# A change to a kernel

A Trainium2 kernel in raw Bass. Each change is traced through the code before it is run; then its result is given, and at the end why.

## The inputs

The reference program's inputs, by name, type and shape:

~~~text
x: float32 [8, 512, 256]
ctx_1024: float32 [8, 512, 256]
mask_Bx1xSxS2_ik1: int32 [8, 1, 512, 512]
mask_Bx1x1xS2_ff0: float32 [8, 1, 1, 512]
L0_xattn_Wv: float32 [256, 256]
L0_xattn_bv: float32 [256]
L0_xattn_Wk: float32 [256, 256]
L0_xattn_bk: float32 [256]
L0_xattn_Wq: float32 [256, 256]
L0_xattn_bq: float32 [256]
L0_xattn_Wo: float32 [256, 256]
L0_xattn_bo: float32 [256]
L0_ffn_W_router: float32 [256, 4]
L0_ffn_W1: float32 [4, 256, 1024]
L0_ffn_b1: float32 [4, 1024]
L0_ffn_Wo: float32 [1024, 256]
L0_ffn_bo: float32 [256]
L0_ffn_ln_gamma: float32 [256]
L0_ffn_ln_beta: float32 [256]
L1_xattn_ln_g: float32 [256]
L1_xattn_ln_b: float32 [256]
L1_xattn_w_in: float32 [1024, 256]
L1_xattn_wp_w1: float32 [128, 256]
L1_xattn_wp_b1: float32 [128]
L1_xattn_wp_ln_g: float32 [128]
L1_xattn_wp_ln_b: float32 [128]
L1_xattn_wp_w2: float32 [3, 128]
L1_xattn_wp_b2: float32 [3]
L1_xattn_w_out: float32 [256, 1024]
L1_xattn_b_out: float32 [256]
L1_ffn_gate_w: float32 [16, 256]
L1_ffn_up_w: float32 [16, 1024, 256]
L1_ffn_up_b: float32 [16, 1024]
L1_ffn_gw: float32 [16, 1024, 256]
L1_ffn_gb: float32 [16, 1024]
L1_ffn_down_w: float32 [16, 256, 1024]
L1_ffn_down_b: float32 [16, 256]
L1_ffn_sh_gate_w: float32 [512, 256]
L1_ffn_sh_up_w: float32 [512, 256]
L1_ffn_sh_down_w: float32 [256, 512]
L2_xattn_Wq: float32 [256, 256]
L2_xattn_bq: float32 [256]
L2_xattn_Wk: float32 [256, 256]
L2_xattn_bk: float32 [256]
L2_xattn_Wv: float32 [256, 256]
L2_xattn_bv: float32 [256]
L2_xattn_Wo: float32 [256, 256]
L2_xattn_bo: float32 [256]
L2_ffn_w1: float32 [256, 1024]
L2_ffn_b1: float32 [1024]
L2_ffn_w2: float32 [1024, 256]
L2_ffn_b2: float32 [256]
L3_xattn_Wq: float32 [256, 256]
L3_xattn_bq: float32 [256]
L3_xattn_Wkv: float32 [256, 512]
L3_xattn_bkv: float32 [512]
L3_xattn_Wp: float32 [256, 256]
L3_xattn_bp: float32 [256]
L3_ffn_Wg: float32 [256, 8]
L3_ffn_We: float32 [8, 256, 256]
L3_ffn_be: float32 [8, 256]
~~~

## The kernel

This version passes the check below. Parts that the changes do not touch are left out, as marked.

~~~python
from contextlib import ExitStack, contextmanager
import concourse.bass as bass
from concourse import mybir
from concourse.alu_op_type import AluOpType as ALU
ACT = mybir.ActivationFunctionType
F32 = mybir.dt.float32
BF16 = mybir.dt.bfloat16
F32R = mybir.dt.float32r
I32 = mybir.dt.int32
U32 = mybir.dt.uint32
AX_X = mybir.AxisListType.X
P = 128
B = 8
S = 512
D = 256
N_TOK = B * S
TB = S // P
NT = N_TOK // P
KD = D // P
# ... lines 20 to 23 left out
def batch_loop(nc, count, sems, build_body):
    with nc.Fori(0, count) as b:
        with nc.Block() as block:
            build_body(block, b)
        for s in sems:
            nc.sync.sem_clear(s)
        nc.all_engine_barrier()
# ... lines 31 to 34 left out
        def sem(name):
            taken.append(held.enter_context(nc.semaphore(prefix + name)))
            return taken[-1]
# ... lines 38 to 41 left out
def chained(eng, sem, base=0):
    count = [0]
# ... lines 44 to 47 left out
    link.count = lambda: count[0]
# ... lines 49 to 52 left out
        def _(sp):
            for tile, src in loads:
                sp.dma_start(tile, src).then_inc(done, 16)
            sp.wait_ge(done, 16 * len(loads))
# ... lines 57 to 60 left out
    sem = ctx.enter_context(stage_semaphores(nc, prefix))
# ... lines 62 to 71 left out
    f.sems = [f.var_ready, f.std_ready, f.xn_ready, f.xT_in_psum, f.xT_ready]
# ... lines 73 to 75 left out
        last = nc.vector.bn_stats(f.stats[:, t, :], tile_of(t))
    link(last)
    for t in range(TB):
        last = nc.vector.bn_aggr(f.meanvar[:, t, :], f.stats[:, t, :])
    link(last)
    nc.vector.tensor_scalar(f.var[:], f.meanvar[:, :, 1], eps, None, ALU.add).then_inc(f.var_ready, 1)
def ln_apply(nc, dve, link, f, tile_of, done=1):
# ... lines 83 to 99 left out
        sem = ctx.enter_context(stage_semaphores(nc, prefix + "ls_"))
# ... lines 101 to 108 left out
            def _(sp):
                for n, (src, _, _) in enumerate(items):
                    if n >= 2:
                        sp.wait_ge(low_done, n - 1)
                    sp.dma_start(part(n), src).then_inc(loaded[n % 2], 16)
            @block.scalar
            def _(act):
                for n, (_, high, _) in enumerate(items):
                    act.wait_ge(loaded[n % 2], 16 * (n // 2 + 1))
                    nc.scalar.copy(high, part(n)).then_inc(high_done, 1)
            @block.vector
            def _(dve):
                for n, (_, high, low) in enumerate(items):
                    dve.wait_ge(high_done, n + 1)
                    nc.vector.tensor_tensor(low, part(n), high.bitcast(F32), ALU.subtract).then_inc(low_done, 1)
                dve.wait_ge(low_done, len(items))
# ... lines 125 to 128 left out
        last = nc.tensor.matmul(out, wl, xh, start=False, stop=stop and n == len(pairs) - 1, **kw)
# ... lines 130 to 136 left out
    def __init__(self, nc, ctx, G, prefix, psT, buffers=2):
        sb = lambda n, s, d=F32: ctx.enter_context(nc.sbuf_tensor(prefix + n, s, d))
        sem = ctx.enter_context(stage_semaphores(nc, prefix + "f_"))
        self.nc, self.G, self.psT = nc, G, psT
# ... lines 141 to 150 left out
    def vector_norm(self, dve, n, b, first=False):
# ... lines 152 to 180 left out
    def tensor_turn(self, pe, n, first=False):
# ... lines 182 to 188 left out
    def parts(self, s, k, cols=slice(0, S)):
# ... lines 190 to 197 left out
        sem = ctx.enter_context(stage_semaphores(nc, "m3_"))
# ... lines 199 to 207 left out
        mx, z, rz = sb("mx", [P, TB]), sb("z", [P, TB]), sb("rz", [P, TB])
# ... lines 209 to 213 left out
        loaded, lower_set, set_up = sem("loaded"), sem("lower_set"), sem("set_up")
        logits_ready, shifted, exp_ready, y_ready, y_used, chain = (
            sem(n) for n in ("logits_ready", "shifted", "exp_ready", "y_ready", "y_used", "chain"))
# ... lines 217 to 295 left out
    sem = ctx.enter_context(stage_semaphores(nc, prefix + "bp_"))
    whole, high, rest = sb("bp_whole", [2, n]), sb("bp_high", [2, n], F32R), sb("bp_rest", [2, n])
    loaded, step = sem("loaded"), sem("step")
    with nc.Block() as block:
        @block.sync
        def _(sp):
            sp.dma_start(whole[:], vector.rearrange("(a n) -> a n", a=1).partition_broadcast(2)).then_inc(loaded, 16)
# ... lines 303 to 315 left out
        def _(pool):
            nc.gpsimd.memset(lower[:], 1.0).then_inc(lower_set, 1)
            pool.wait_ge(lower_set, 1)
            nc.gpsimd.affine_select(out=lower[:], in_=lower[:], compare_op=ALU.is_gt, fill=0.0, base=0,
                                    pattern=[[1, E], [-1, E]], channel_multiplier=0).then_inc(lower_set, 1)
            pool.wait_ge(lower_set, 2)
# ... lines 322 to 326 left out
        last = nc.vector.tensor_tensor(eq[:, t], rows, cols, ALU.is_equal)
    link(last)
    for t in range(TB):
        last = nc.vector.tensor_tensor(eq[:, t], eq[:, t], lower[:], ALU.mult)
# ... lines 331 to 333 left out
def moe_top1(nc, A, G):
    E, F = 4, 1024
    MF = F // P
    LOW_ROW = 32
    ROWS = LOW_ROW + E
    with ExitStack() as ctx:
        sb = lambda n, s, d=F32: ctx.enter_context(nc.sbuf_tensor("m0_" + n, s, d))
        psum = lambda n, s, d=F32: ctx.enter_context(nc.psum_tensor("m0_" + n, s, d))
        sem = ctx.enter_context(stage_semaphores(nc, "m0_"))
# ... lines 343 to 366 left out
        loaded, consts_set, set_up = sem("loaded"), sem("consts_set"), sem("set_up")
# ... lines 368 to 370 left out
        h_free, parts_free, y_taken, y_stats_done, y_stats_seen, y_var_ready, y_std_ready, chain, tail_chain = (
            sem(n) for n in ("h_free", "parts_free", "y_taken", "y_stats_done", "y_stats_seen", "y_var_ready", "y_std_ready",
                             "chain", "tail_chain"))
# ... lines 374 to 401 left out
            def _(pool):
                ones = y[0:E, 0].rearrange("p t d -> p (t d)")[:, 0:E * P].rearrange("p (e q) -> p e q", e=E)
                nc.gpsimd.memset(ones, 0.0).then_inc(consts_set, 1)
                pool.wait_ge(consts_set, 3)
                nc.gpsimd.affine_select(out=ones, in_=ones, compare_op=ALU.not_equal, fill=1.0, base=0,
                                        pattern=[[-1, E], [0, P]], channel_multiplier=1).then_inc(consts_set, 1)
# ... lines 408 to 588 left out
def pwl_ffn(nc, A, G):
    F = 1024
# ... lines 591 to 595 left out
    with ExitStack() as ctx:
        sb = lambda n, s, d=F32: ctx.enter_context(nc.sbuf_tensor("p2_" + n, s, d))
        psum = lambda n, s, d=F32: ctx.enter_context(nc.psum_tensor("p2_" + n, s, d))
        sem = ctx.enter_context(stage_semaphores(nc, "p2_"))
# ... lines 600 to 605 left out
        b1, b2, ones2 = sb("b1", [2, F], F32R), sb("b2", [2, D], F32R), sb("ones2", [2, S], F32R)
# ... lines 607 to 624 left out
            def _(dve):
                for tile, value in ((rounder, ROUNDER), (unrounder, -ROUNDER / Q), (knot0, -ROUNDER * KNOT),
                                    (knot1, KNOT - ROUNDER * KNOT)):
                    nc.vector.memset(tile[:], value).then_inc(consts_set, 1)
                dve.wait_ge(consts_set, 4)
        with nc.Block() as block:
            @block.tensor
            def _(pe):
                def hidden(number, m, s):
# ... lines 634 to 661 left out
            def _(act):
                act.sem_inc(psH_free, AHEAD)
                act.sem_inc(y_free, 1)
                def steps(number, m):
# ... lines 666 to 702 left out
            def _(pool):
                def fall(number, m):
                    pool.wait_ge(g_ready, number + 1)
                    pool.wait_ge(t_ready, number + 1)
                    nc.gpsimd.tensor_tensor(drop[:, m % 2, :], g0[:, m % 2, :], g1[:, m % 2, :], ALU.subtract).then_inc(drop_ready, 1)
                fall(0, 0)
                batches(pool, lambda b, u: [fall(b * MF + m + 1, (m + 1) % MF) for m in range(MF)])
# ... lines 710 to 753 left out
H = 16
DH = D // H
VW = DH + 1
VP = 32
# ... lines 758 to 772 stand in the diff
        sem = ctx.enter_context(stage_semaphores(nc, nm))
        psT, psK, psQ = psum("psT", [P, KD, S]), psum("psK", [P, KD, S]), psum("psQ", [P, KD, S])
        psV = psum("psV", [P, TB, D])
        f = Front(nc, ctx, G, nm, psT)
# ... lines 777 to 780 left out
        V = sb("V", [P, 2, TB, H, VP])
        kf, qf, rest_k, rest_q = (sb(n, [P, KD, S]) for n in ("kf", "qf", "rest_k", "rest_q"))
        kp, qp = sb("kp", [P, 2, 3, KD, S], BF16), sb("qp", [P, 2, 3, KD, S], BF16)
        loaded, set_up = sem("loaded"), sem("set_up")
        cT_loaded, v_stored, k_stored, q_stored = ([sem(n + "0"), sem(n + "1")] for n in ("cT_loaded", "v_stored", "k_stored", "q_stored"))
# ... lines 786 to 794 left out
            def _(sp):
                for tile, src in ((bq[:], w.bq), (bk[:], w.bk), (bv[:], bcast_row(w.bv))):
                    sp.dma_start(tile, src).then_inc(loaded, 16)
                sp.wait_ge(loaded, 48)
# ... lines 799 to 808 left out
        def rounds(eng, step):
# ... lines 810 to 812 left out
        with nc.Block() as block:
            @block.sync
            def _(sp):
                sp.dma_start(cT[:, 0], ctxT[:, :, 0:S]).then_inc(cT_loaded[0], 16)
                def store_parts(third, parts, dram, stored, b, u):
# ... lines 818 to 824 stand in the diff
                    sp.dma_start(cT[:, 1 - u], ctxT[:, :, bass.ds(((b + 1) % B) * S, S)]).then_inc(cT_loaded[1 - u], 16)
                    sp.wait_ge(v_taken, b + 2)
                    sp.sem_inc(seen, 1)
                    sp.dma_start(v_dram[bass.ds(b, 1)].rearrange("a t p c -> p (a t) c"), V[:, u].rearrange("p t h v -> p t (h v)")
                                 ).then_inc(v_stored[u], 16)
                    store_parts(k_third, kp, k_dram, k_stored, b, u)
                    store_parts(q_third, qp, q_dram, q_stored, b, u)
# ... lines 832 to 839 stand in the diff
                f.tensor_turn(pe, 0, first=True)
                def project(out, n, moving):
                    wh, wl = parts_of[n]
# ... lines 843 to 846 left out
                def step(b, u, i):
# ... lines 848 to 859 left out
                    project(psQ, "wq", lambda k: f.parts(u, k)).then_inc(q_in_psum, 1)
                    f.tensor_turn(pe, b + 1)
                rounds(pe, step)
            @block.scalar
            def _(act):
# ... lines 865 to 878 stand in the diff
                    last.then_inc(first, 1)
                f.scalar_roots(act, 0)
                context_high(0, 1)
# ... lines 882 to 894 left out
            def _(dve):
# ... lines 896 to 921 left out
                rounds(dve, step)
def attention(nc, A, G, nm, w, q_scale, hidden=None, added=None):
    mask_row = STACK
# ... lines 925 to 934 stand in the diff
        sb = lambda n, s, d=F32: ctx.enter_context(nc.sbuf_tensor(nm + n, s, d))
        psum = lambda n, s, d=F32: ctx.enter_context(nc.psum_tensor(nm + n, s, d))
        sem = ctx.enter_context(stage_semaphores(nc, nm))
        wo, bo = sb("wo", [P, KD, D]), sb("bo", [P, D])
        qs, ks = sb("qs", [P, PAIR, H, S], BF16), sb("ks", [P, PAIR, H, S], BF16)
        V = sb("V", [P, PAIR, TB, H, VP])
        mx = sb("mx", [P, PAIR, NG, GH, TB])
        nmx, nrest = sb("nmx", [P, TB, GH]), sb("nrest", [P, TB, GH])
        nparts = sb("nparts", [P, TB, 3, GH], BF16)
        npartsT = sb("npartsT", [3 * GH, S], BF16)
        pT = sb("pT", [P, 2, TB, S])
        oh = sb("oh", [P, GH, P])
        rden, oraw, on = sb("rden", [P, GH, TB]), sb("oraw", [P, GH, TB, VW]), sb("on", [P, TB, D])
        oT = sb("oT", [P, KD, S])
        psA = psum("psA", [P, 2, 2, S])
        psS = psum("psS", [P, 2, S])
        psO = psum("psO", [P, GH, P])
        psX = psum("psX", [P, S])
        loaded, set_up = sem("loaded"), sem("set_up")
        group_loaded = [[sem(f"group_loaded{p}{g}") for g in range(NG)] for p in range(PAIR)]
        max_stored = [[sem(f"max_stored{p}{g}") for g in range(NG)] for p in range(PAIR)]
        v_loaded = [sem("v_loaded0"), sem("v_loaded1")]
        a_ready, a_used, max_ready, s_ready, exp_done, head_done, pv_done, o_copied, oh_ready, on_ready = (
            sem(n) for n in ("a_ready", "a_used", "max_ready", "s_ready", "exp_done", "head_done", "pv_done", "o_copied",
# ... lines 959 to 977 stand in the diff
                         v_dram[bass.ds(b, 1)].rearrange("a t p c -> p (a t) c")).then_inc(v_loaded[par], 16)
        if added is not None:
            madd, mparts, mrest = sb("madd", [B, S]), sb("mparts", [B, 3, S], BF16), sb("mrest", [B, S])
            with nc.Block() as block:
                @block.sync
                def _(sp):
                    sp.dma_start(madd[:], added.rearrange("b x y s -> b (x y s)")).then_inc(loaded, 16)
                    sp.wait_ge(set_up, 1)
                    for i in range(3):
                        sp.dma_start(added_dram[i].rearrange("(b s) -> b s", b=B), mparts[:, i, :]).then_inc(loaded, 16)
                    sp.wait_ge(loaded, 16 * 6)
                @block.vector
                def _(dve):
                    link = chained(dve, chain)
                    dve.wait_ge(loaded, 16 * 3)
                    split_parts(nc, link, madd[:], [mparts[:, i, :] for i in range(3)], mrest[:]).then_inc(set_up, 1)
# ... lines 994 to 996 left out
        if hidden is not None:
            mask, maskT, score = hidden
            m_int = sb("m_int", [P, TB, S], I32)
            hide_q, hide_k = sb("hide_q", [P, PAIR, TB, S], BF16), sb("hide_k", [P, PAIR, TB, S], BF16)
# ... lines 1001 to 1004 left out
            score_bias = sb("score_bias", [P, 1])
            mask4 = mask.rearrange("b x (t p) s -> b p (x t) s", p=P)
            maskT4 = maskT.rearrange("b (t p) s -> b p t s", p=P)
        def load_mask(sp, which, b):
            sp.dma_start(m_int[:], which[bass.ds(b, 1)].rearrange("a p t s -> p (a t) s")).then_inc(mask_loaded, 16)
        def mask_by_query(link, par):
            link(nc.gpsimd.tensor_scalar(hide_q[:, par], m_int[:], 0.0, HIDDEN, ALU.is_equal, ALU.mult))
            return least_maximum(link, par)
        def least_maximum(link, par):
            src, n = hide_q[:, par], S // 2
            while n:
                link(nc.gpsimd.tensor_tensor(lower_half[:, :, 0:n], src[:, :, 0:n], src[:, :, n:2 * n], ALU.add))
                src, n = lower_half, n // 2
            link(nc.gpsimd.tensor_scalar(least[:, par], lower_half[:, :, 0], 0.0, HIDDEN, ALU.is_equal, ALU.mult))
            return nc.gpsimd.tensor_scalar(least[:, par], least[:, par], score, None, ALU.add)
        def mask_by_key(link, par):
            link(nc.gpsimd.tensor_scalar(is_hidden[:], m_int[:], 0.0, None, ALU.is_equal))
# ... lines 1022 to 1073 stand in the diff
                    last.then_inc(bias_added, 1)
# ... lines 1075 to 1087 stand in the diff
                    u, h = t // H, t % H
# ... lines 1089 to 1095 stand in the diff
                        q = 2 * half + j
                        last = nc.tensor.matmul(psA[:, n % 2, j, :], qs[0:max_row, par, h, q * P:(q + 1) * P],
                                                ks[0:max_row, par, h, :], start=True, stop=True)
                    last.then_inc(a_ready, 1)
                def exp_scores(t, kt):
# ... lines 1101 to 1126 stand in the diff
                        last.then_inc(pv_done, 1)
                def use_psX(what, n, k):
                    if k > 0:
                        pe.wait_ge(x_free, k)
# ... lines 1131 to 1142 stand in the diff
                        for q in range(TB):
                            last = nc.tensor.transpose(xb[0:3 * GH, q * P:(q + 1) * P], nparts[:, q, :, :], G.identb[:])
                    elif what == "heads":
                        pe.wait_ge(oh_ready, n + 1)
# ... lines 1147 to 1173 left out
            def _(act):
                for t in range(steps):
                    for what, n, k in at(t - 1, "sums", "max", "turn"):
                        act.wait_ge(x_full, k + 1)
                        if what == "sums":
                            nc.scalar.copy(usum[:, n % TB], psX[:, 0:H * VW].rearrange("p (h v) -> p h v", h=H)).then_inc(x_free, 1)
                        elif what == "turn":
                            e = nc.scalar.copy(oT[:, n % KD, :], psX[:])
                            e.then_inc(x_free, 1)
                            act.wait_ge(x_free, k + 1)
                            act.sem_inc(oT_ready, 1)
# ... lines 1185 to 1207 stand in the diff
                        if g > 0:
                            act.wait_ge(x_full, count[("heads", g - 1)] + 1)
                        nc.scalar.copy(oh[:], psO[:]).then_inc(o_copied, 1)
                        act.wait_ge(o_copied, g + 1)
                        act.sem_inc(oh_ready, 1)
                    if t < n_heads:
                        for kt in range(TB):
                            n = TB * t + kt
                            act.wait_ge(s_ready, n + 1)
                            if t >= 2 and kt == 0:
                                act.wait_ge(pv_done, t - 1)
# ... lines 1219 to 1227 stand in the diff
                def split_maxima(n):
                    par, g = a_par(n // NG), n % NG
                    if hidden is not None:
# ... lines 1231 to 1236 left out
                def take_output(n, k):
                    u, g = n // NG, n % NG
                    heads = slice(g * GH, (g + 1) * GH)
# ... lines 1240 to 1250 left out
                    nc.vector.tensor_tensor(on[:].rearrange("p q (h d) -> p h q d", h=H)[:, heads], oraw[:, :, :, 0:DH],
                                            rden[:].unsqueeze(3).to_broadcast([P, GH, TB, DH]), ALU.mult).then_inc(on_ready, 1)
                def add_out(n, k):
                    u, r = n // 2, n % 2
                    dve.wait_ge(bias_added, u + 1)
                    dve.wait_ge(x_full, k + 1)
                    tiles = G.X[:, bass.ds((first + u) * TB + 2 * r, 2), :]
# ... lines 1258 to 1263 stand in the diff
                    for what, n, k in at(t - 1, "heads", "out"):
                        (take_output if what == "heads" else add_out)(n, k)
# ... lines 1266 to 1273 stand in the diff
                            if hidden is None:
                                nc.vector.tensor_reduce(mx[:, par, h // GH, h % GH, 2 * half:2 * half + 2], psA[:, n % 2], AX_X,
                                                        ALU.max).then_inc(a_used, 1)
                            else:
# ... lines 1278 to 1282 left out
                                last.then_inc(a_used, 1)
                                dve.wait_ge(a_used, n + 1)
                        if h % GH == GH - 1:
# ... lines 1286 to 1331 stand in the diff
                for par in range(PAIR):
                    sp.wait_ge(v_loaded[par], (B // PAIR + 1) * 16)
                    for g in range(NG):
                        sp.wait_ge(group_loaded[par][g], (B // PAIR + 1) * 16 * LOADS)
                        sp.wait_ge(max_stored[par][g], (B // PAIR + 1 - par) * 48)
# ... lines 1337 to 1340 left out
def attention0(nc, A, G):
    w = AttentionWeights(*(A["L0_xattn_" + n] for n in ("Wq", "Wk", "Wv", "Wo", "bq", "bk", "bv", "bo")))
    scale = 1.0 / D**0.5
# ... lines 1344 to 1353 left out
LD = 128
# ... lines 1355 to 1359 left out
        sem = ctx.enter_context(stage_semaphores(nc, "l1_"))
# ... lines 1361 to 1372 left out
def cosine_sums(nc, A, G, z_dram, gsum):
    with ExitStack() as ctx:
        sb = lambda n, s, d=F32: ctx.enter_context(nc.sbuf_tensor("l1s_" + n, s, d))
        psum = lambda n, s, d=F32: ctx.enter_context(nc.psum_tensor("l1s_" + n, s, d))
        sem = ctx.enter_context(stage_semaphores(nc, "l1s_"))
# ... lines 1378 to 1383 left out
        loaded, set_up, cx_loaded = sem("loaded"), sem("set_up"), sem("cx_loaded")
        zq_ready, zk_ready, zT_in_psum, zT_ready = sem("zq_ready"), sem("zk_ready"), sem("zT_in_psum"), sem("zT_ready")
        sums_ready, z_stored, chain = sem("sums_ready"), sem("z_stored"), sem("chain")
        sems = [*f.sems, cx_loaded, zq_ready, zk_ready, zT_in_psum, zT_ready, sums_ready, z_stored, chain]
# ... lines 1388 to 1390 left out
            def _(dve):
                nc.vector.memset(gsum[:], 0.0).then_inc(set_up, 1)
                nc.vector.memset(ones[:], 1.0).then_inc(set_up, 1)
                dve.wait_ge(set_up, 2)
        ctx_rows = A["ctx_1024"].rearrange("b (t p) d -> b p t d", p=P)
        def body(block, b):
            cols = bass.ds(b * S, S)
            @block.sync
            def _(sp):
                sp.dma_start(cx[:], ctx_rows[bass.ds(b, 1)].rearrange("a p t d -> p (a t) d")).then_inc(cx_loaded, 16)
                for i in range(2):
                    sp.wait_ge(zT_ready, i + 1)
                    sp.dma_start(z_dram[i].rearrange("(k p) t -> p k t", p=P)[:, :, cols], zT[:, i]).then_inc(z_stored, 16)
                sp.wait_ge(z_stored, 32)
# ... lines 1405 to 1420 left out
            def _(act):
                for i in range(3):
                    ln_roots(nc, act, f, done=i + 1)
                for i in range(2):
                    act.wait_ge(zT_in_psum, i + 1)
                    nc.scalar.copy(zT[:, i], psT[:, i]).then_inc(zT_ready, 1)
# ... lines 1427 to 1455 left out
def cosine_weights(nc, A, G, win, gsum, coef, wwh):
    with ExitStack() as ctx:
        sb = lambda n, s, d=F32: ctx.enter_context(nc.sbuf_tensor("l1w_" + n, s, d))
        psum = lambda n, s, d=F32: ctx.enter_context(nc.psum_tensor("l1w_" + n, s, d))
        sem = ctx.enter_context(stage_semaphores(nc, "l1w_"))
# ... lines 1461 to 1465 left out
        w2, b2 = sb("w2", [LD, 3]), sb("b2", [LH, 3])
        norm, score, decorr = sb("norm", [LH, 1]), sb("score", [LH, 1]), sb("decorr", [LH, 1])
# ... lines 1468 to 1470 left out
        lo, mx, ex, z, rz, w = (sb(n, s) for n, s in (("lo", [LH, 3]), ("mx", [LH, 1]), ("ex", [LH, 3]), ("z", [LH, 1]),
                                                      ("rz", [LH, 1]), ("w", [LH, 3])))
# ... lines 1473 to 1477 left out
        loaded, step, chain = sem("loaded"), sem("step"), sem("chain")
# ... lines 1479 to 1574 left out
def cosine_apply(nc, A, G, z_dram, win, wout, bout, coef, wwh):
    KW = LD + 1
    with ExitStack() as ctx:
        sb = lambda n, s, d=F32: ctx.enter_context(nc.sbuf_tensor("l1a_" + n, s, d))
        psum = lambda n, s, d=F32: ctx.enter_context(nc.psum_tensor("l1a_" + n, s, d))
        sem = ctx.enter_context(stage_semaphores(nc, "l1a_"))
# ... lines 1581 to 1594 left out
        chain, set_up = sem("chain"), sem("set_up")
        sems = [*z_loaded, f_in_psum, f_taken, nsq_ready, norm_ready, kh_ready, qh_ready, kv_in_psum, kv_ready, g_in_psum,
                g_taken, gm_in_psum, gm_ready, q_in_psum, q_taken, ratioT_in_psum, ratioT_ready, y_ready, y_taken, chain]
        with nc.Block() as block:
            @block.vector
            def _(dve):
                nc.vector.memset(rm[:], 0.0).then_inc(set_up, 1)
                dve.wait_ge(set_up, 1)
# ... lines 1603 to 1606 left out
            def _(sp):
                for i in range(2):
                    sp.dma_start(zT[:, i], z_dram[i].rearrange("(k p) t -> p k t", p=P)[:, :, bass.ds(b * S, S)]
                                 ).then_inc(z_loaded[i], 16)
                for i in range(2):
                    sp.wait_ge(z_loaded[i], 16)
# ... lines 1613 to 1734 left out
CE = 16
# ... lines 1736 to 1739 left out
SB = 4
# ... lines 1741 to 1753 left out
def shared_expert(nc, A, G, rows_dram, sT_dram, x_dram):
    MF = SHF // P
    with ExitStack() as ctx:
        sb = lambda n, s, d=F32: ctx.enter_context(nc.sbuf_tensor("sh_" + n, s, d))
        psum = lambda n, s, d=F32: ctx.enter_context(nc.psum_tensor("sh_" + n, s, d))
        sem = ctx.enter_context(stage_semaphores(nc, "sh_"))
# ... lines 1760 to 1766 left out
        score, scoreT = sb("score", [P, TB, CE]), sb("scoreT", [CE, S])
# ... lines 1768 to 1900 left out
        sem = ctx.enter_context(stage_semaphores(nc, "ch_"))
# ... lines 1902 to 1904 left out
        count = sb("count", [P, 1])
# ... lines 1906 to 1917 left out
        psC, psS, psI = psum("psC", [P, S]), psum("psS", [P, NT, CE]), psum("psI", [P, CE, 2 * SB])
        loaded, iotas, set_up, chain = sem("loaded"), sem("iotas"), sem("set_up"), sem("chain")
# ... lines 1920 to 1923 left out
            def _(sp):
                chunks = sT_dram.rearrange("e (c s) -> c e s", s=S)
                for c in range(CHUNKS):
                    sp.dma_start(s128[c * CE:(c + 1) * CE, :], chunks[c]).then_inc(loaded, 16)
                sp.dma_start(s16[:], sT_dram).then_inc(loaded, 16)
                sp.wait_ge(loaded, 16 * (CHUNKS + 1))
            @block.gpsimd
            def _(pool):
                nc.gpsimd.iota(same_i[:], [[-1, P]], base=P, channel_multiplier=1).then_inc(iotas, 1)
                nc.gpsimd.iota(iota_i[:], [[1, P]], base=0, channel_multiplier=0).then_inc(iotas, 1)
                nc.gpsimd.iota(part_i[:], [[0, 1]], base=0, channel_multiplier=1).then_inc(iotas, 1)
                pool.wait_ge(iotas, 3)
# ... lines 1936 to 1963 left out
            def _(pe):
                for n in range(PASS):
                    pe.wait_ge(counted, n + 1)
                    nc.tensor.matmul(psC[:, 0:1], same[:], count[:], start=True, stop=True).then_inc(summed, 1)
# ... lines 1968 to 1995 left out
            def _(pe):
                nc.tensor.matmul(psI[:].rearrange("p e j -> p (e j)"), zeros[:], zeros[:], start=True, stop=True)
                pe.wait_ge(slot_ready, 1)
                for c in range(NT):
                    last = nc.tensor.transpose(psS[:, c, :], rank[:, c * P:(c + 1) * P], G.ident[0:CE, 0:CE])
                last.then_inc(slotT_ready, 1)
# ... lines 2002 to 2006 left out
            def _(dve):
                for n in range(ROUND):
                    if n >= 2:
                        dve.wait_ge(hot_used, n - 1)
                    where = slot_p[:, bass.ds(i * ROUND + n, 1), :].rearrange("p a e -> p (a e)").unsqueeze(2).to_broadcast([P, CE, P])
                    nc.vector.tensor_tensor(hot_p[:, n % 2], where, iota_p[:].unsqueeze(1).to_broadcast([P, CE, P]),
                                            ALU.is_equal).then_inc(hot_ready, 1)
# ... lines 2014 to 2024 left out
            def _(dve):
                nc.vector.tensor_scalar(token[:], psI[:, :, SB:], float(P), None, ALU.mult).then_inc(index_ready, 1)
                dve.wait_ge(index_ready, 1)
                nc.vector.tensor_tensor(index[:], token[:], psI[:, :, 0:SB], ALU.add).then_inc(index_ready, 1)
                dve.wait_ge(index_ready, 2)
# ... lines 2030 to 2037 left out
        sem = ctx.enter_context(stage_semaphores(nc, "ex_"))
# ... lines 2039 to 2054 left out
        gathered, added = G.gathered, G.added
# ... lines 2056 to 2253 left out
        sem = lambda n: ctx.enter_context(nc.semaphore(n))
        G = Shared()
        G.X = sb("X", [P, NT, D])
        G.ident = sb("ident", [P, P])
        G.identb = sb("identb", [P, P], BF16)
        G.gathered, G.added = [sem("gathered0"), sem("gathered1")], sem("added")
        x_loaded, ident_set, stored = sem("x_loaded"), sem("ident_set"), sem("stored")
# ... lines 2261 to 2264 left out
            def _(sp):
                sp.dma_start(G.X[:], x_dram).then_inc(x_loaded, 16)
                sp.wait_ge(x_loaded, 16)
# ... lines 2268 to 2280 left out
            def _(sp):
                sp.dma_start(out_dram, G.X[:]).then_inc(stored, 16)
                sp.wait_ge(stored, 16)
# ... lines 2284 to 2315 left out
~~~

## The check

Each version is built for the chip and then run in the instruction-level simulator with its race detector on. The run must end, and the outputs must be finite and agree with the reference within bounds. A version can fail by a data race, a semaphore race, a deadlock, NaN or inf, wrong values, a read of memory that it has not written, or a refusal by the build. The simulator fills memory that was never written with NaN and refuses most reads of bytes that still belong to an earlier tile.

## Change 1, to the kernel above

~~~diff
--- before.py
+++ after.py
@@ -758,15 +758,18 @@
 GH = 4
 NG = H // GH
 HIDDEN = -1e30
-Q_PARTS = (0, 0, 1, 1, 0, 2)
-K_PARTS = (0, 1, 0, 1, 2, 0)
+Q_PARTS = (0, 0, 0, 1, 1, 2)
+K_PARTS = (0, 1, 2, 0, 1, 0)
+RUNS = ((0, 3), (3, 2), (5, 1))
 STACK = len(Q_PARTS) * DH
+TWO_ONES = 1.0 + 127.0 / 2**16
 def split_parts(nc, link, src, parts, rest):
     link(nc.vector.tensor_copy(parts[0], src))
     link(nc.vector.tensor_tensor(rest, src, parts[0], ALU.subtract))
     link(nc.vector.tensor_copy(parts[1], rest))
     return nc.vector.tensor_tensor(parts[2], rest, parts[1], ALU.subtract)
 def attention_projections(nc, A, G, nm, q_dram, k_dram, v_dram, w, q_scale):
+    STORES = 3 * KD * 16
     with ExitStack() as ctx:
         sb = lambda n, s, d=F32: ctx.enter_context(nc.sbuf_tensor(nm + n, s, d))
         psum = lambda n, s, d=F32: ctx.enter_context(nc.psum_tensor(nm + n, s, d))
@@ -818,7 +821,9 @@
                     sp.wait_ge(third, b + 1)
                     sp.sem_inc(seen, 1)
                     for n in range(3):
-                        sp.dma_start(dram[n].rearrange("(k p) t -> p k t", p=P)[:, :, bass.ds(b * S, S)], parts[:, u, n]).then_inc(stored[u], 16)
+                        for k in range(KD):
+                            heads = dram[n, bass.ds(b, 1), :, k * P // DH:(k + 1) * P // DH, :]
+                            sp.dma_start(heads.rearrange("a d h t -> (a h) d t"), parts[:, u, n, k, :]).then_inc(stored[u], 16)
                 def step(b, u, i):
                     sp.wait_ge(cT_low, b + 1)
                     sp.sem_inc(seen, 1)
@@ -832,8 +837,8 @@
                 rounds(sp, step)
                 for u in range(2):
                     sp.wait_ge(v_stored[u], (B // 2 + 1) * 16)
-                    sp.wait_ge(k_stored[u], (B // 2 + 1) * 48)
-                    sp.wait_ge(q_stored[u], (B // 2 + 1) * 48)
+                    sp.wait_ge(k_stored[u], (B // 2 + 1) * STORES)
+                    sp.wait_ge(q_stored[u], (B // 2 + 1) * STORES)
                     sp.wait_ge(cT_loaded[u], (B // 2 + 1 - u) * 16)
             @block.tensor
             def _(pe):
@@ -865,14 +870,14 @@
                 act.sem_inc(k_first, 1)
                 act.sem_inc(q_first, 1)
                 for u in range(2):
-                    act.sem_inc(k_stored[u], 48)
-                    act.sem_inc(q_stored[u], 48)
+                    act.sem_inc(k_stored[u], STORES)
+                    act.sem_inc(q_stored[u], STORES)
                 def context_high(u, n):
                     act.wait_ge(cT_loaded[u], n * 16)
                     nc.scalar.copy(cT_h[:, u], cT[:, u]).then_inc(cT_high, 1)
                 def first_part(in_psum, stored, ps, whole, parts, bias, scale, first, b, u, i):
                     act.wait_ge(in_psum, b + 1)
-                    act.wait_ge(stored[u], i * 48 + 48)
+                    act.wait_ge(stored[u], i * STORES + STORES)
                     for m in range(KD):
                         nc.scalar.activation(whole[:, m, :], ps[:, m, :], ACT.Identity, bias=bias[:, m:m + 1], scale=scale)
                         last = nc.scalar.activation(parts[:, u, 0, m, :], ps[:, m, :], ACT.Identity, bias=bias[:, m:m + 1], scale=scale)
@@ -925,10 +930,11 @@
     max_row = STACK + (3 if added is not None else 0)
     ROWS = max_row + 3
     PAIR = 2
-    LOADS = 2 * len(Q_PARTS) + (added is not None)
+    LONG = 4
+    LOADS = 2 * len(RUNS) + (added is not None)
     with ExitStack() as ctx:
-        q_dram = nc.dram_tensor(nm + "q_parts", [3, D, N_TOK], BF16).ap()
-        k_dram = nc.dram_tensor(nm + "k_parts", [3, D, N_TOK], BF16).ap()
+        q_dram = nc.dram_tensor(nm + "q_parts", [3, B, DH, H, S], BF16).ap()
+        k_dram = nc.dram_tensor(nm + "k_parts", [3, B, DH, H, S], BF16).ap()
         v_dram = nc.dram_tensor(nm + "v", [B, TB, P, H * VP], F32).ap()
         added_dram = nc.dram_tensor(nm + "added_parts", [3, N_TOK], BF16).ap()
         attention_projections(nc, A, G, nm + "p_", q_dram, k_dram, v_dram, w, q_scale)
@@ -959,19 +965,22 @@
                              "oh_ready", "on_ready"))
         x_full, x_free, oT_ready, bias_added, chain, e0_ready = (
             sem(n) for n in ("x_full", "x_free", "oT_ready", "bias_added", "chain", "e0_ready"))
+        turned_out = sem("turned_out")
         mask_loaded, mask_done, pool_chain = sem("mask_loaded"), sem("mask_done"), sem("pool_chain")
         sems = [a_ready, a_used, max_ready, s_ready, exp_done, head_done, pv_done, o_copied, oh_ready, on_ready, x_full,
-                x_free, oT_ready, bias_added, chain, e0_ready, mask_loaded, mask_done, pool_chain]
+                x_free, oT_ready, bias_added, chain, e0_ready, turned_out, mask_loaded, mask_done, pool_chain]
         load_weights(nc, [(wo[:], w.Wo.rearrange("(k p) d -> p k d", p=P)), (bo[:], bcast_row(w.bo))], loaded)
-        def load_group(sp, par, g, b):
-            heads = slice(g * GH, (g + 1) * GH)
-            for stack, dram, which in ((qs, q_dram, Q_PARTS), (ks, k_dram, K_PARTS)):
-                for r, part in enumerate(which):
-                    src = dram[part, g * GH * DH:(g + 1) * GH * DH, :].rearrange("(h d) t -> d h t", d=DH)
-                    sp.dma_start(stack[r * DH:(r + 1) * DH, par, heads, :], src[:, :, bass.ds(b * S, S)]
+        def load_stacks(sp, par, g, count, b):
+            heads = slice(g * GH, (g + count) * GH)
+            for first, run in RUNS:
+                part = Q_PARTS[first]
+                for stack, src in ((qs, q_dram[part:part + 1, bass.ds(b, 1), :, heads, :].rearrange("r a d h t -> r (a d) (h t)")
+                                    .to_broadcast([run, DH, count * GH * S])),
+                                   (ks, k_dram[0:run, bass.ds(b, 1), :, heads, :].rearrange("r a d h t -> r (a d) (h t)"))):
+                    sp.dma_start(stack[first * DH:(first + run) * DH, par, heads, :].rearrange("p h t -> p (h t)"), src
                                  ).then_inc(group_loaded[par][g], 16)
             if added is not None:
-                src = added_dram[:, bass.ds(b * S, S)].unsqueeze(1).to_broadcast([3, GH, S])
+                src = added_dram[:, bass.ds(b * S, S)].unsqueeze(1).to_broadcast([3, count * GH, S])
                 sp.dma_start(ks[mask_row:mask_row + 3, par, heads, :], src).then_inc(group_loaded[par][g], 16)
         def load_values(sp, par, b):
             sp.dma_start(V[:, par].rearrange("p t h v -> p t (h v)"),
@@ -1022,52 +1031,89 @@
             return nc.gpsimd.tensor_scalar(hide_k[:, par], is_hidden[:], HIDDEN, None, ALU.mult)
         def uses_of(body):
             found = []
-            for g in range(NG * (PAIR if body else 1)):
+            for g in range(NG * (LONG if body else 1)):
                 found.append((4 * g + 4, "max", g))
                 if body:
                     found.append((4 * g + 5, "heads", g))
             if body:
-                for u in range(PAIR):
+                for u in range(LONG):
                     if hidden is not None:
                         found += [(H * u + 1 + q, "sums", TB * u + q) for q in range(TB)]
                     found += [(H * u + 18 + k, "turn", KD * u + k) for k in range(KD)]
                     found += [(H * u + 22 + r, "out", 2 * u + r) for r in range(2)]
             return sorted(found)
         def program(block, i, body):
-            uses = uses_of(body)
-            count = {(what, n): k for k, (_, what, n) in enumerate(uses)}
-            n_heads = H * (PAIR if body else 1)
-            steps = max(s for s, _, _ in uses) + 2
-            first = i * PAIR
+            steps_of_psX = uses_of(body)
+            count = {(what, n): k for k, (_, what, n) in enumerate(steps_of_psX)}
+            n_heads = H * (LONG if body else 1)
+            steps = max(s for s, _, _ in steps_of_psX) + 2
+            first = i * LONG
             def a_par(u):
-                return (1 - u) if body else 0
+                return (u + 1) % PAIR if body else 0
+            def uses(u):
+                return i * (LONG // PAIR) + u // PAIR + 1 if body else 1
             def at(step, *whats):
-                return [(what, n, k) for k, (s, what, n) in enumerate(uses) if s == step and what in whats]
+                return [(what, n, k) for k, (s, what, n) in enumerate(steps_of_psX) if s == step and what in whats]
+            def store_maxima(sp, par, g, n):
+                sp.wait_ge(turned_out, n + 1)
+                for r in range(3):
+                    sp.dma_start(qs[max_row + r:max_row + r + 1, par, g * GH:(g + 1) * GH, :],
+                                 npartsT[r * GH:(r + 1) * GH, :]).then_inc(max_stored[par][g], 16)
             @block.sync
             def _(sp):
                 if not body:
+                    if added is not None:
+                        sp.wait_ge(set_up, 2)
+                    for par in range(PAIR):
+                        load_stacks(sp, par, 0, NG, par)
+                        if hidden is not None and par == 0:
+                            load_mask(sp, mask4, 0)
+                        load_values(sp, par, par)
+                    for par in range(PAIR):
+                        sp.wait_ge(group_loaded[par][0], 16 * LOADS)
+                        for g in range(1, NG):
+                            sp.sem_inc(group_loaded[par][g], 16 * LOADS)
+                        if hidden is not None:
+                            sp.wait_ge(mask_done, par + 1)
+                            load_mask(sp, (maskT4, mask4)[par], par)
+                    for g in range(NG):
+                        store_maxima(sp, 0, g, g)
+                    for g in range(NG):
+                        sp.wait_ge(max_stored[0][g], 48)
                     return
                 if hidden is not None:
                     load_mask(sp, maskT4, (first + 1) % B)
-                for u in range(PAIR):
+                for u in range(LONG):
                     b2 = (first + u + 2) % B
                     for g in range(NG):
                         sp.wait_ge(head_done, u * H + (g + 1) * GH)
-                        load_group(sp, u, g, b2)
+                        load_stacks(sp, u % PAIR, g, 1, b2)
                         if hidden is not None and g == 0:
                             sp.wait_ge(mask_done, 2 * u + 1)
                             load_mask(sp, mask4, b2)
-                        if hidden is not None and g == 2 and u == 0:
+                        if hidden is not None and g == 2 and u < LONG - 1:
                             sp.wait_ge(mask_done, 2 * u + 2)
                             load_mask(sp, maskT4, b2)
+                        store_maxima(sp, a_par(u), g, u * NG + g)
                     sp.wait_ge(pv_done, (u + 1) * H)
-                    load_values(sp, u, b2)
+                    load_values(sp, u % PAIR, b2)
             @block.gpsimd
             def _(pool):
+                link = chained(pool, pool_chain)
                 if not body:
+                    nc.gpsimd.memset(ks[STACK:P].bitcast(F32), TWO_ONES).then_inc(set_up, 1)
+                    pool.wait_ge(set_up, 1)
+                    if hidden is not None:
+                        nc.gpsimd.memset(score_bias[:], score)
+                        pool.wait_ge(mask_loaded, 16)
+                        mask_by_query(link, 0).then_inc(mask_done, 1)
+                        pool.wait_ge(mask_loaded, 32)
+                        mask_by_key(link, 0).then_inc(mask_done, 1)
+                        pool.wait_ge(mask_loaded, 48)
+                        mask_by_query(link, 1).then_inc(mask_done, 1)
+                        pool.wait_ge(mask_done, 3)
                     return
-                link = chained(pool, pool_chain)
-                for u in range(PAIR):
+                for u in range(LONG):
                     for t in range(TB):
                         tile = G.X[:, (first + u) * TB + t, :]
                         last = nc.gpsimd.tensor_tensor(tile, tile, bo[:], ALU.add)
@@ -1075,13 +1121,13 @@
                     if hidden is not None:
                         pool.wait_ge(mask_loaded, 16 * (2 * u + 1))
                         pool.wait_ge(x_free, count[("sums", TB * u + TB - 1)] + 1)
-                        mask_by_key(link, 1 - u).then_inc(mask_done, 1)
+                        mask_by_key(link, a_par(u)).then_inc(mask_done, 1)
                         pool.wait_ge(mask_loaded, 16 * (2 * u + 2))
-                        if u == 1:
-                            pool.wait_ge(a_used, 2 * H)
-                        mask_by_query(link, u).then_inc(mask_done, 1)
+                        if u > 0:
+                            pool.wait_ge(a_used, 2 * H * u)
+                        mask_by_query(link, u % PAIR).then_inc(mask_done, 1)
                 if hidden is not None:
-                    pool.wait_ge(mask_done, 4)
+                    pool.wait_ge(mask_done, 2 * LONG)
             @block.tensor
             def _(pe):
                 def maxima_scores(t, half):
@@ -1089,7 +1135,7 @@
                     par, n = a_par(u), 2 * t + half
                     if half == 0 and h % GH == 0:
                         g = h // GH
-                        pe.wait_ge(group_loaded[par][g], (i + 1 + u) * (16 * LOADS) if body else 16 * LOADS)
+                        pe.wait_ge(group_loaded[par][g], uses(u + 1) * (16 * LOADS))
                     if n >= 2:
                         pe.wait_ge(a_used, n - 1)
                     for j in range(2):
@@ -1101,26 +1147,26 @@
                     u, h = t // H, t % H
                     n = TB * t + kt
                     if kt == 0 and h % GH == 0:
-                        pe.wait_ge(max_stored[u][h // GH], (i + 1) * 48)
+                        pe.wait_ge(max_stored[u % PAIR][h // GH], uses(u) * 48)
                     if n >= 2:
                         pe.wait_ge(exp_done, n - 1)
                     if hidden is not None:
-                        if t == H and kt == 0:
-                            pe.wait_ge(mask_done, 1)
-                        nc.tensor.matmul(psS[:, n % 2, :], G.identb[:], hide_k[:, u, kt, :], start=True, stop=False)
-                    nc.tensor.matmul(psS[:, n % 2, :], ks[0:ROWS, u, h, kt * P:(kt + 1) * P], qs[0:ROWS, u, h, :],
+                        if u > 0 and h == 0 and kt == 0:
+                            pe.wait_ge(mask_done, 2 * u - 1)
+                        nc.tensor.matmul(psS[:, n % 2, :], G.identb[:], hide_k[:, u % PAIR, kt, :], start=True, stop=False)
+                    nc.tensor.matmul(psS[:, n % 2, :], ks[0:ROWS, u % PAIR, h, kt * P:(kt + 1) * P], qs[0:ROWS, u % PAIR, h, :],
                                      start=(hidden is None), stop=True).then_inc(s_ready, 1)
                 def values(t, kts):
                     u, h = t // H, t % H
                     for kt in kts:
                         if kt == 0:
                             if h == 0:
-                                pe.wait_ge(v_loaded[u], (i + 1) * 16)
+                                pe.wait_ge(v_loaded[u % PAIR], uses(u) * 16)
                             if h % GH == 0 and t >= GH:
                                 pe.wait_ge(o_copied, t // GH)
                         pe.wait_ge(exp_done, TB * t + kt + 1)
                         for q in range(TB):
-                            last = nc.tensor.matmul(psO[q * VP:(q + 1) * VP, h % GH, :], V[:, u, kt, h, :],
+                            last = nc.tensor.matmul(psO[q * VP:(q + 1) * VP, h % GH, :], V[:, u % PAIR, kt, h, :],
                                                     pT[:, t % 2, kt, q * P:(q + 1) * P], start=(kt == 0), stop=(kt == TB - 1),
                                                     skip_group_check=True)
                     if kts[-1] == TB - 1:
@@ -1131,12 +1177,12 @@
                     if what == "sums":
                         u, q = n // TB, n % TB
                         if q == 0:
-                            pe.wait_ge(v_loaded[u], (i + 1) * 16)
-                            if u == 1:
-                                pe.wait_ge(mask_done, 1)
+                            pe.wait_ge(v_loaded[u % PAIR], uses(u) * 16)
+                            if u > 0:
+                                pe.wait_ge(mask_done, 2 * u - 1)
                         for kt in range(TB):
                             last = nc.tensor.matmul(psX[:, 0:H * VW], is_hidden[:, kt, q * P:(q + 1) * P],
-                                                    V[:, u, kt, :, 0:VW], start=(kt == 0), stop=(kt == TB - 1))
+                                                    V[:, u % PAIR, kt, :, 0:VW], start=(kt == 0), stop=(kt == TB - 1))
                     elif what == "max":
                         pe.wait_ge(max_ready, n + 1)
                         xb = psX[:].bitcast(BF16)
@@ -1185,23 +1231,21 @@
                         else:
                             g, par = n % NG, a_par(n // NG)
                             if n == 0 and body:
-                                act.wait_ge(max_stored[0][NG - 1], (i + 1) * 48)
+                                act.wait_ge(max_stored[0][NG - 1], uses(0) * 48)
                             if n > 0:
                                 pg, pp = (n - 1) % NG, a_par((n - 1) // NG)
-                                rounds = (i + 1 + (1 if pp == 0 else 0)) if body else 1
-                                act.wait_ge(max_stored[pp][pg], rounds * 48)
+                                act.wait_ge(max_stored[pp][pg], uses((n - 1) // NG + 1) * 48)
                             nc.scalar.copy(npartsT[:], psX[:].bitcast(BF16)[0:3 * GH, 0:S]).then_inc(x_free, 1)
                             act.wait_ge(x_free, k + 1)
-                            for r in range(3):
-                                act.dma_start(qs[max_row + r:max_row + r + 1, par, g * GH:(g + 1) * GH, :],
-                                              npartsT[r * GH:(r + 1) * GH, :]).then_inc(max_stored[par][g], 16)
+                            act.sem_inc(turned_out, 1)
                     if not body:
                         continue
                     if hidden is not None and t % H == 1 and t < n_heads:
-                        if t > H:
-                            act.wait_ge(on_ready, NG - 1)
-                            act.wait_ge(max_ready, NG)
-                        nc.scalar.activation(e0_of(t // H), mx[:, t // H], ACT.Exp, bias=score_bias[:], scale=-1.0).then_inc(e0_ready, 1)
+                        u = t // H
+                        if u > 0:
+                            act.wait_ge(on_ready, NG * u - 1)
+                            act.wait_ge(max_ready, NG * u)
+                        nc.scalar.activation(e0_of(u), mx[:, u % PAIR], ACT.Exp, bias=score_bias[:], scale=-1.0).then_inc(e0_ready, 1)
                     if t % GH == 1 and GH < t <= n_heads + 1:
                         g = t // GH - 1
                         act.wait_ge(pv_done, (g + 1) * GH)
@@ -1219,9 +1263,6 @@
                             nc.scalar.activation(pT[:, t % 2, kt, :], psS[:, n % 2, :], ACT.Exp).then_inc(exp_done, 1)
                         act.wait_ge(exp_done, TB * (t + 1))
                         act.sem_inc(head_done, 1)
-                if not body:
-                    for g in range(NG):
-                        act.wait_ge(max_stored[0][g], 48)
             @block.vector
             def _(dve):
                 link = chained(dve, chain)
@@ -1258,6 +1299,11 @@
                     nc.vector.tensor_tensor(tiles, tiles, psX[:].rearrange("p (q d) -> p q d", q=2), ALU.add).then_inc(x_free, 1)
                     if r == 1:
                         dve.wait_ge(x_free, k + 1)
+                if not body:
+                    if added is not None:
+                        nc.vector.memset(qs[STACK:P].bitcast(F32), TWO_ONES).then_inc(set_up, 1)
+                    if hidden is not None:
+                        dve.wait_ge(mask_done, 1)
                 for t in range(steps):
                     if t % GH == 0 and GH <= t <= n_heads:
                         split_maxima(t // GH - 1)
@@ -1266,8 +1312,8 @@
                     if t < n_heads:
                         u, h = t // H, t % H
                         par = a_par(u)
-                        if hidden is not None and u == 1 and h == 0:
-                            dve.wait_ge(mask_done, 2)
+                        if hidden is not None and u > 0 and h == 0:
+                            dve.wait_ge(mask_done, 2 * u)
                         for half in range(2):
                             n = 2 * t + half
                             dve.wait_ge(a_ready, n + 1)
@@ -1286,46 +1332,14 @@
                             dve.wait_ge(a_used, 2 * t + 2)
         if hidden is not None:
             e0_both = sb("e0_both", [P, PAIR, NG, GH, TB])
-            e0_of = lambda u: e0_both[:, u]
+            e0_of = lambda u: e0_both[:, u % PAIR]
             scored = sb("scored2", [P, 2, S], BF16)
-        with nc.Block() as block:
-            @block.sync
-            def _(sp):
-                sp.wait_ge(set_up, 2)
-                for par in range(PAIR):
-                    load_values(sp, par, par)
-                    for g in range(NG):
-                        load_group(sp, par, g, par)
-                if hidden is not None:
-                    for n, (which, b) in enumerate(((maskT4, 0), (mask4, 0), (mask4, 1))):
-                        if n > 0:
-                            sp.wait_ge(mask_done, n)
-                        load_mask(sp, which, b)
-            @block.gpsimd
-            def _(pool):
-                if hidden is not None:
-                    link = chained(pool, pool_chain)
-                    nc.gpsimd.memset(score_bias[:], score)
-                    pool.wait_ge(mask_loaded, 16)
-                    mask_by_key(link, 0).then_inc(mask_done, 1)
-                    pool.wait_ge(mask_loaded, 32)
-                    mask_by_query(link, 0).then_inc(mask_done, 1)
-                    pool.wait_ge(mask_loaded, 48)
-                    mask_by_query(link, 1).then_inc(mask_done, 1)
-                    pool.wait_ge(mask_done, 3)
-            @block.vector
-            def _(dve):
-                nc.vector.memset(qs[STACK:P], 1.0).then_inc(set_up, 1)
-                nc.vector.memset(ks[STACK:P], 1.0).then_inc(set_up, 1)
-        for s in (mask_loaded, mask_done, pool_chain):
-            nc.sync.sem_clear(s)
-        nc.all_engine_barrier()
         with nc.Block() as block:
             program(block, 0, body=False)
         for s in sems:
             nc.sync.sem_clear(s)
         nc.all_engine_barrier()
-        batch_loop(nc, B // PAIR, sems, lambda block, i: program(block, i, body=True))
+        batch_loop(nc, B // LONG, sems, lambda block, i: program(block, i, body=True))
         with nc.Block() as block:
             @block.sync
             def _(sp):
~~~

### Trace

1. The diff, hunk by hunk.
- Constants: `Q_PARTS`/`K_PARTS` are reordered, and `RUNS` and `TWO_ONES` are new.
- Projections: parts are stored per `k` into `[3, B, DH, H, S]` DRAM, with 96 counts per round (`STORES`).
- `LONG = 4` and `LOADS` change; `load_stacks` replaces `load_group`; `turned_out` is new and is cleared with `sems`.
- `program`: four batches per trip, with `uses(u)` and `u % PAIR`. SP now stores the maxima, and the set-up work moves into the `body=False` pass.
- The separate set-up block, its three clears and its barrier disappear. `e0_of` takes `u % PAIR`, and the loop runs `B // LONG` = 2 trips.

2. Do the runs give the same stacks? Run (0,3) pairs Q part 0 with K parts 0,1,2; run (3,2) pairs Q part 1 with K 0,1; run (5,1) pairs Q part 2 with K 0. That is exactly `Q_PARTS`/`K_PARTS`. Rows are 0..47, 48..79 and 80..95. Source and destination both hold run·16·(heads·512) elements. The views differ in rank, but the kept max copy `[4, 512]` into `[1, 4, 512]` already differs that way.

3. Is the store layout right? Partition p of chunk k is head `k*8 + p//16`, dim `p%16`. `"a d h t -> (a h) d t"` walks 8 heads, then 16 dims, so p maps correctly. DMAs per round are 3·2, giving 96 = `STORES`. Preload plus four rounds gives 5·96 = `(B // 2 + 1) * STORES`.

4. Is `TWO_ONES` two bf16 ones? The word 0x3F803F80 has mantissa 0x003F80 more than 1.0: 16256/2^23 = 127/2^16. It matches, and 96..127 is a legal 32-partition start.

5. `qs[STACK:P]` is now set only with `added`. Without it `max_row` = 96 and `ROWS` = 99, so `qs` rows 96..98 come from `store_maxima` and `maxima_scores` reads only 0..95. No unwritten row is read. With it, `qs` rows 96..98 are ones and 99..101 are maxima, while `ks` 96..98 come from `added_dram` and 99..101 are ones.

6. Group counters, in units of 16·`LOADS`. After the prelude each is 1: g=0 by DMA, g=1..3 by `sp.sem_inc` after the wait on g=0. In trip 0 the maxima at u=0 need par 1 at `uses(1)`=1. At u=1 par 0 needs 2, from the reload at u=0. At u=3 par 0 needs 3, from the reloads at u=0 and u=2. Trip 1, u=0 needs par 1 at 3, from u=1 and u=3. The last total is 5, which the final wait names.

7. `max_stored`: par 0 starts at 48. Stores go to `a_par(u)` = 1,0,1,0, so totals are 5·48 and 4·48, agreeing with `(B // PAIR + 1 - par) * 48`. The ACT overwrite of `npartsT` for n waits on the n−1 store. For n=0 in trip 1, `uses(0)`=3 on par 0 g=3, which is 1 plus two stores. It holds.

8. Can SP's new order deadlock? At u, g=0 SP waits `head_done` 16u+4, then `mask_done` 2u+1, then `turned_out` 4u+1. ACT copies max 4u at t=16u+5 after the store of 4u−1, which SP issued in round u−1 after `turned_out` 4u (t=16u+1). The "sums" copy that Pool needs also falls at t=16u+5, without waiting on this store. Scores of u+1 group 0 need the store only at 16u+16. No cycle.

9. Masks in the body: loads are 1 + 2·4 − 1 = 8, against Pool's last wait 16·8. By-key at u fills `hide_k[a_par(u)]` for u+1, and PE waits `2 * u - 1`. By-query at u fills `hide_q[u % PAIR]` for the maxima at u+1, and DVE waits `2 * u`. The old `hide_k` readers (scores of u−1) precede the "sums" of u on PE, whose `x_free` Pool awaits; the Trainium skill's TensorE page says matmuls complete in program order. This closes.

10. `e0_both[:, u % 2]` at u=2 overwrites batch 0's values. `act.wait_ge(on_ready, NG * u - 1)` is 7, beyond batch 0's four outputs. The `e0_ready` wait in `take_output` is in left-out lines.

11. Prelude masks: by-query 0 at 16, by-key 0 at 32, by-query 1 at 48. SP loads the second after `mask_done` 1 and the third after 2. DVE waits 1. In order.

12. `set_up` with `added`. Pool issues `memset(ks[STACK:P]...).then_inc(set_up, 1)` followed by `pool.wait_ge(set_up, 1)`. DVE, in the same block, issues `memset(qs[STACK:P]...).then_inc(set_up, 1)`. What is the starting value? The `added` block leaves 1. The old code's `sp.wait_ge(set_up, 2)` guarded both memsets, whose two increments came after that, so a start of 1 would have let the mask load race the `ks` memset. Lines 994 to 996 are left out, but the passing version implies a start of 0.

13. So from 0, who can lift it to 1? Either memset. Nothing orders Pool before DVE, and the architecture page of the Trainium skill describes engines as independent instruction streams synchronised only by semaphores. Pool's wait for its own memset can therefore be met by DVE's increment. The data stay safe, because `sp.wait_ge(set_up, 2)` needs both before the loads and SP ends the block later. The wait itself is still ambiguous: different increments can meet it.

14. Does the same hold without `added`? There only Pool increments `set_up`, so that call is clean. By contrast `dve.wait_ge(set_up, 2)` in `cosine_sums` has both increments on DVE.

15. Weighing. Layout, counters, buffer reuse and queue order all close. The one open place is `pool.wait_ge(set_up, 1)` in the `added` call, where two unordered increments from two engines can each satisfy a wait for 1. Values would come out right, so the forecast is a report of a semaphore race in the prelude. The remaining doubt is whether the detector flags a wait that SP's wait for 2 makes harmless.

Verdict before the run: it fails with a semaphore race (chance of passing: 40 in 100).

### Result

The version failed with a semaphore race.

~~~text
SemaphoreRace: Pool (I-21855) waits for semaphore $193 a3_set_up >= 1, which can be met by Pool (I-21594) (incremented it to 1) and also by DVE (I-21742) (incremented it to 2): on hardware the wait may pass after either.
~~~

## Trying a fix

Steps 12 and 13 found it: on `a3_set_up`, `pool.wait_ge(set_up, 1)` can be met by Pool's I-21594 or DVE's I-21742. Pool's wait must count both memsets when `added` is given, and stay at 1 otherwise, where only Pool increments.

~~~diff
--- before.py
+++ after.py
@@ -1103,5 +1103,5 @@
                 if not body:
                     nc.gpsimd.memset(ks[STACK:P].bitcast(F32), TWO_ONES).then_inc(set_up, 1)
-                    pool.wait_ge(set_up, 1)
+                    pool.wait_ge(set_up, 2 if added is not None else 1)
                     if hidden is not None:
                         nc.gpsimd.memset(score_bias[:], score)
~~~

A wait for 2 from 0 needs both increments, so neither memset alone can meet it, just as in `sp.wait_ge(set_up, 2)`. DVE issues its memset before any wait, so Pool cannot deadlock. Without `added` the count stays 1. The remaining risk is a second fault behind this one, in the new SP order of stores and reloads, in the counts over two trips, or in left-out lines. The traced counts close, so a pass is likely. Chance of passing: 85 in 100.

The patched version passed the check.

The run confirms that the report is gone and the outputs agree; the patched version was not run on a chip. The patch cures the ambiguous wait. It also adds an order that the data do not need: in the `added` call Pool now holds for DVE's memset too. "Pool's wait must count both memsets" is too strong, since a semaphore raised by Pool alone would serve as well.

## Why change 1 failed

The rule: an increment that a `wait_ge` does not count, but that can meet it in place of one it counts, must be ordered after the wait, or after the increments that the wait counts. Pool's wait for 1 counts one memset, and the other engine's memset is ordered after neither. In the first kernel both memsets sat on DVE, and `sp.wait_ge(set_up, 2)` needed both. The printed code points to the checker alone objecting: after an early pass Pool goes on to `return`, with at most mask work before it that does not touch `ks`, while SP holds the loads until both memsets have signalled. By that reading the patch makes the wait exact and leaves the values as they were.

The trace in hindsight. Step 13 decided the case and holds: it named both increments and the wait for 1. Step 12 rested on left-out lines 994 to 996 for a start of 0; the message confirms it, since Pool's increment brought the value to 1. Step 10 left the `e0_ready` wait to unseen lines; the patched version passed with that code unchanged, which supports the closing in the simulator. Step 8 says that the "sums" copy falls at t=16u+5 "without waiting on this store". Read as the store of 4u−1, that is false: `sorted(found)` puts "max" before "sums" at step 16u+4, so ACT makes the copy of max 4u first, behind its wait for that store. SP issues that store in round u−1, so there is still no cycle. Step 15's doubt, whether a wait made harmless by SP's wait for 2 is still reported, is settled: it is.

To carry over. When work moves to another engine but keeps a shared semaphore, list every increment of that semaphore. For each wait below the total, check that every increment that it does not count, but that can meet it in place of one it counts, is ordered after the wait or after those it counts, even if another engine's wait for the total protects the data.
